# A change to a kernel

A Trainium2 kernel in raw Bass. Each change is traced through the code before it is run; then its result is given, and at the end why.

## The inputs

From the reference program:

~~~python
kernel_name = 'mk_metaformer_d4_conv_nhwc768_r4_90e6b5'
~~~

The reference program's inputs, by name, type and shape:

~~~text
x: float32 [1, 16, 16, 192]
L0_conv_wq: float32 [12, 16, 192]
L0_conv_bq: float32 [12, 16]
L0_conv_wk: float32 [12, 16, 192]
L0_conv_bk: float32 [12, 16]
L0_conv_wv: float32 [12, 16, 192]
L0_conv_bv: float32 [12, 16]
L0_conv_rel_pos_h: float32 [31, 16]
L0_conv_rel_pos_w: float32 [31, 16]
L0_conv_proj_w: float32 [192, 192]
L0_conv_proj_b: float32 [192]
L0_ffn_Wg: float32 [192, 8]
L0_ffn_W1: float32 [8, 192, 768]
L0_ffn_b1: float32 [8, 768]
L0_ffn_W2: float32 [8, 768, 192]
L0_ffn_b2: float32 [8, 192]
L1_conv_qkv_w: float32 [192, 576]
L1_conv_qkv_b: float32 [576]
L1_conv_proj_w: float32 [192, 192]
L1_conv_proj_b: float32 [192]
L1_conv_rel_pos_h: float32 [63, 16]
L1_conv_rel_pos_w: float32 [63, 16]
L1_ffn_Wr: float32 [192, 8]
L1_ffn_br: float32 [8]
L1_ffn_Wfc: float32 [8, 192, 768]
L1_ffn_bfc: float32 [8, 768]
L1_ffn_Wproj: float32 [8, 768, 192]
L1_ffn_bproj: float32 [8, 192]
L2_conv_qkv_w: float32 [192, 576]
L2_conv_qkv_b: float32 [576]
L2_conv_proj_w: float32 [192, 192]
L2_conv_proj_b: float32 [192]
L2_conv_rel_pos_h: float32 [63, 16]
L2_conv_rel_pos_w: float32 [63, 16]
L2_ffn_ln1_w: float32 [192]
L2_ffn_ln2_w: float32 [192]
L2_ffn_c_attn_w: float32 [576, 192]
L2_ffn_c_proj_w: float32 [192, 192]
L2_ffn_w_g: float32 [8, 192]
L2_ffn_c_fc: float32 [8, 192, 768]
L2_ffn_c_proj_e: float32 [8, 768, 192]
L3_conv_gate_w: float32 [8, 192]
L3_conv_w1: float32 [8, 768, 192]
L3_conv_b1: float32 [8, 768]
L3_conv_w2: float32 [8, 192, 768]
L3_conv_b2: float32 [8, 192]
L3_conv_ws1: float32 [768, 192]
L3_conv_bs1: float32 [768]
L3_conv_ws2: float32 [192, 768]
L3_conv_bs2: float32 [192]
L3_ffn_Wg_s: float32 [1, 192, 384]
L3_ffn_Wu_s: float32 [1, 192, 384]
L3_ffn_Wd_s: float32 [1, 384, 192]
L3_ffn_Wg_r: float32 [8, 192, 384]
L3_ffn_Wu_r: float32 [8, 192, 384]
L3_ffn_Wd_r: float32 [8, 384, 192]
L3_ffn_W_router: float32 [192, 8]
L3_ffn_expert_bias: float32 [8]
~~~

## The kernel

This version passes the check below. Parts that the changes do not touch are left out, as marked.

~~~python
from contextlib import ExitStack
import concourse.bass as bass
from concourse import mybir
F32 = mybir.dt.float32
F32R = mybir.dt.float32r
U32 = mybir.dt.uint32
ALU = mybir.AluOpType
ACT = mybir.ActivationFunctionType
AX = mybir.AxisListType
P = 128
SIDE = 16
T = SIDE * SIDE
TT = T // P
C = 192
KC = 2
CH = C // KC
CR = C - P
NH = 12
HD = C // NH
SLOT = 64
PAIRS = NH // 2
GROUPS = NH // 4
REL = 2 * SIDE - 1
RELS = 2 * REL
RELW = RELS * NH
RELH = RELW // KC
E = 8
HB = 3
SB = 2
# ... lines 30 to 32 left out
CONST = {}
# ... lines 34 to 36 left out
    CONST[_name] = slice(_at, _at + _n)
    _at += _n
CONST_W = _at
ATTN = (dict(rel=True, eps=1e-6), dict(rel=True, eps=1e-6), dict(rel=True, eps=1e-6), dict(rel=False, eps=1e-5))
# ... lines 41 to 52 left out
BLOCKS = (("attn", 0), ("moe", 0), ("attn", 1), ("moe", 1), ("attn", 2), ("attn", 3), ("moe", 2), ("moe", 3), ("moe", 4))
LN_WEIGHT = {("attn", 3): 0, ("moe", 2): 1}
def metaformer_kernel(nc, a, out):
    ctx = ExitStack()
    with ctx:
        def sb(name, shape, dt=F32):
            return ctx.enter_context(nc.sbuf_tensor(name, shape, dt))
        def sem(name):
# ... lines 61 to 67 stand in the diff
        minus_half = sb("minus_half", [P, TT])
        rstd = sb("rstd", [P, TT])
        xn = sb("xn", [P, TT, C + CR])
        xT = sb("xT", [P, KC, T])
        consts = sb("consts", [P, CONST_W])
        ident = consts[:, CONST["ident"]]
        wqkv = sb("wqkv", [CH, 4, KC, 3 * C])
# ... lines 75 to 108 stand in the diff
        b2 = sb("b2", [9, 3, C])
# ... lines 110 to 116 stand in the diff
        logits = sb("logits", [P, TT, E])
        top8 = sb("top8", [P, TT, 8])
        top_i = sb("top_i", [P, TT, 8], U32)
# ... lines 120 to 122 left out
        first = sb("first", [P, TT, E])
# ... lines 124 to 127 left out
        place = sb("place", [P, TT, E])
        gates = sb("gates", [P, TT, E + 1])
        gT = sb("gT", [E + 1, T])
        disp = probs[:, 0].rearrange("p t h k -> p t (h k)")
# ... lines 132 to 138 stand in the diff
        B_KT, B_QT = (0, 1, 2), (3, 4, 5)
        B_S, B_PT, B_O, B_PROJ = ((6, 7), (0, 1)), (2, 3), (4, 5, 4), (6, 7)
        B_H, B_Y, B_R, B_B2 = (0, 1, 2), (3, 4), 5, 6
        B_LN, B_WARM = (7, 6), 0
        B_XD, B_HP, B_HT, B_YP, B_SUM = (0, 1), ((0, 1), (2, 3)), (5, 6), 7, 4
        x_in, ident_in, c_in, wqkv0_in = sem("x_in"), sem("identity_in"), sem("consts_in"), sem("first_wqkv_in")
# ... lines 145 to 147 left out
        w2_in = [sem(f"expert_w2_in{s}") for s in range(8)]
        rel_out = [sem(f"rel_to_dram{t}") for t in range(TT)]
        rel_in = [sem(f"rel_from_dram{t}") for t in range(TT)]
# ... lines 151 to 157 stand in the diff
        qk_psum, k_ready = sem("qk_psum"), sem("k_ready")
        rel_psum, rel_dve, rel_act = sem("rel_psum"), sem("rel_copied_dve"), sem("rel_copied_act")
        q_ready, q_rel_ready, q_clear = sem("q_ready"), sem("q_rel_ready"), sem("q_rel_cleared")
        kw_psum, kw_act, kw_dve = sem("keys_w_psum"), sem("keys_w_act"), sem("keys_w_dve")
        v_psum, v_ready = sem("v_psum"), sem("v_ready")
        kT_psum, kT_dve, kT_act = sem("kT_psum"), sem("kT_dve"), sem("kT_act")
        qT_psum, qT_dve, qT_act = sem("qT_psum"), sem("qT_dve"), sem("qT_act")
        s_psum, nmax_ready, exp_ready = sem("scores_psum"), sem("nmax_ready"), sem("exp_ready")
# ... lines 166 to 168 left out
        proj_psum = sem("proj_psum")
# ... lines 170 to 191 left out
        def keys_of(n, t):
            return (t + 1) * P if n == 3 else T
        def scores_bank(n, p, t):
            return bank[B_S[p % 2][t]][:, :].rearrange("p (h k) -> p h k", h=2)[:, :, 0:keys_of(n, t)]
# ... lines 196 to 199 left out
        def rel_ap(i, t, along):
            step_h, step_w = SIDE * RELW, RELW
            if along == 0:
                first_at, step_h = t * (SIDE // TT) * NH, step_h + NH
            else:
                first_at, step_w = REL * NH, step_w + NH
            return bass.AP(scratch.tensor, i * T * RELW + t * P * RELW + first_at,
# ... lines 207 to 219 stand in the diff
            def load_expert(m, j, i):
                e = 2 * j + i
                s = e if m == 2 else (i + SHIFT[m]) % 2
                first = isinstance(j, int) and j == 0
                last = 2 * j + BASE[m] + i - 1
                two_slots = s < 2 and not (first and m in (0, 3))
                if s in (4, 5):
# ... lines 227 to 232 stand in the diff
                    sp.wait_ge(w1_lo_ready, 3 * last)
                n2 = a[f"M{m}_w2"].shape[2]
                sp.dma_start(w1[s][0:a[f"M{m}_w1"].shape[1], :], a[f"M{m}_w1"][bass.ds(e, 1)].rearrange("a p n -> (a p) n"))\
                    .then_inc(w1_in[s], 16)
                if two_slots:
                    sp.wait_ge(y_psum, 2 * last)
                sp.dma_start(w2[s][:, 0:n2], a[f"M{m}_w2"][bass.ds(e, 1)].rearrange("a p n -> (a p) n"))\
                    .then_inc(w2_in[s], 16)
            def load_attn(i):
                if i:
                    sp.dma_start(wqkv[:, i], a[f"A{i}_wqkv"]).then_inc(aw_in[i], 16)
                if ATTN[i]["rel"]:
                    sp.dma_start(bq_col[:, i], a[f"A{i}_bq"]).then_inc(aw_in[i], 16)
                    sp.dma_start(reltab[:, i], a[f"A{i}_reltab"]).then_inc(aw_in[i], 16)
                    sp.dma_start(bqkv[:, i], a[f"A{i}_bqkv"].partition_broadcast(P)).then_inc(aw_in[i], 16)
                    sp.dma_start(bproj[:, i], a[f"A{i}_bproj"].partition_broadcast(P)).then_inc(aw_in[i], 16)
                sp.dma_start(wproj[:, i], a[f"A{i}_wproj"]).then_inc(aw_in[i], 16)
            def load_small(m):
                sp.dma_start(wr[0:a[f"M{m}_wr"].shape[0], m], a[f"M{m}_wr"]).then_inc(mw_in[m], 16)
                if MOE[m]["rbias"]:
                    for t in range(TT):
                        sp.dma_start(rbias[:, m // 4, t], a[f"M{m}_rbias"].partition_broadcast(P)).then_inc(mw_in[m], 16)
                if MOE[m]["b"]:
                    n = MOE[m]["n"]
                    k = (0, 1, None, 2)[m]
                    sp.dma_start(b1[:, k, 0:n * 2 * HB], a[f"M{m}_b1"]).then_inc(mw_in[m], 16)
                    sp.dma_start(b2[0:n, k], a[f"M{m}_b2"]).then_inc(mw_in[m], 16)
# ... lines 260 to 267 stand in the diff
                    if ATTN[n]["rel"]:
                        for t in range(TT):
                            sp.wait_ge(rel_dve, TT * n + t + 1)
                            sp.wait_ge(rel_act, TT * n + t + 1)
                            offsets = sides(n) * REL
                            sp.dma_start(scratch[n, t * P:(t + 1) * P, 0:offsets * NH],
                                         relall[:, t, 0:offsets].rearrange("p r n -> p (r n)")).then_inc(rel_out[t], 16)
# ... lines 275 to 281 stand in the diff
                            load_expert(n, 0, i)
                        load_attn(n + 1)
                        load_small(n + 1)
                    elif n == 2:
# ... lines 286 to 288 left out
                        sp.dma_start(lnw[:, :, :], a["lnw"]).then_inc(mw_in[2], 16)
# ... lines 290 to 304 left out
            sp.wait_ge(acc_done, 2 * BASE[-1])
            sp.dma_start(out.rearrange("(t p) c -> p t c", p=P), x[:, :, :]).then_inc(y_out, 16)
            sp.wait_ge(y_out, 16)
        @block.gpsimd
        def _(pool):
            def ln(n):
# ... lines 311 to 337 stand in the diff
                        pool.wait_ge(rinv_ready, TT * g + t + 1)
                        keys = keys_of(n, t)
                        pr = probs[:, p % 2, t, :, 0:keys]
                        pool.tensor_tensor(pr, pr, rinv[:, p % 2, t].unsqueeze(2).broadcast_to([P, 2, keys]), ALU.mult)\
                            .then_inc(p_ready, 1)
            def split(m, j, i):
# ... lines 344 to 347 left out
                for b in range(SB):
# ... lines 349 to 353 left out
                    at = 2 * (HB - SB + b) * C
                    w = w2[s][:, at:at + 2 * C].rearrange("p (c n) -> p c n", c=2)
                    parts = w2_hl[:, 2 * b:2 * (b + 1)]
                    one = consts[:, CONST["ones"]][:, 0:1].unsqueeze(1).broadcast_to([P, 2, C])
                    pool.tensor_tensor(parts[:, :, 0], w, one, ALU.mult).then_inc(w2_hi_ready, 1)
                    pool.wait_ge(w2_hi_ready, SB * g + b + 1)
                    pool.tensor_tensor(parts[:, :, 1], w, parts[:, :, 0].bitcast(F32), ALU.subtract).then_inc(w2_lo_ready, 1)
            nln = 1
            for kind, n in BLOCKS:
                if kind == "attn":
                    if n == 3:
                        ln(nln)
                        nln += 1
                    if n > 0:
                        ln(nln)
                        nln += 1
                    attn(n)
# ... lines 371 to 391 left out
        def _(act):
            def x_transposed(k, weight):
                kind, n = BLOCKS[k]
                split_too = kind == "moe" and not MOE[n]["cap"]
                rows = P if split_too else CH
                for t in range(TT if split_too else 0):
                    act.wait_ge(xT_psum, TT * k + t + 1)
                    act.activation(xT_hi[:, :, t * P:(t + 1) * P], ln_bank(t, P), ACT.Copy).then_inc(xT_hi_ready, 1)
# ... lines 400 to 408 left out
            def attn(n):
                if ATTN[n]["rel"]:
                    for t in range(TT):
                        act.wait_ge(rel_psum, 4 * n + 2 * t + 2)
                        offsets = sides(n) * REL
                        act.activation(relall[:, t, 0:offsets, NH // 2:NH],
# ... lines 415 to 432 stand in the diff
                        for h in range(2):
                            act.activation(probs[:, p % 2, t, h, 0:keys_of(n, t)], scores_bank(n, p, t)[:, h], ACT.Exp,
                                           bias=nmax[:, p % 2, t, h:h + 1],
                                           accum_out=rsum[:, p % 2, t, h:h + 1]).then_inc(exp_ready, 1)
                def outputs(g):
                    act.wait_ge(o_psum, n * PAIRS + 2 * (g + 1))
                    act.activation(oT[:, g, :], bank[B_O[g]][:, 0:T], ACT.Copy).then_inc(o_ready, 1)
                exps(0)
                exps(1)
                for p in range(PAIRS):
                    act.wait_ge(pT_psum, n * PAIRS + p + 1)
                    act.activation(pT[:, p % 2, 0].rearrange("p h t -> p (h t)"), bank[B_PT[0]][:, :], ACT.Copy).then_inc(pT_act, 1)
# ... lines 445 to 449 left out
            def split(m, j, i, b):
# ... lines 451 to 453 left out
                act.activation(w1_cols(w1_hi, b), w1_cols(w1[s], b), ACT.Copy).then_inc(w1_hi_ready, 1)
            def places():
                act.wait_ge(xd_psum, 1)
                act.activation(xdT[:, 0], bank[B_XD[0]][0:CH, :], ACT.Copy, scale=lnw[:, 1, 0:1]).then_inc(xd_act, 1)
# ... lines 458 to 466 left out
                act.activation(combT[:, 2:4, :].rearrange("p a t -> p (a t)"), bank[B_HT[1]][:, :], ACT.Copy).then_inc(combT_act, 1)
                for ep in range(EP):
                    act.wait_ge(hpT_psum, 2 * ep + 1)
                    act.activation(hplaceT[:, 0:384], bank[B_HT[0]][:, 0:384], ACT.Copy).then_inc(hpT_act, 1)
                    if ep + 1 < EP:
                        gelu(ep + 1)
            def moe(m, k):
# ... lines 474 to 480 left out
                def expert(j, i, last=False):
                    g = BASE[m] + i
                    for b in range(HB):
                        act.wait_ge(h_psum, 3 * (2 * j + g) + b + 1)
                        if cfg["act"] == "glu":
                            act.activation(silu_g[:, b, :], bank[B_H[b]][:, 0:T], ACT.Silu).then_inc(silu_ready, 1)
# ... lines 487 to 489 left out
                        else:
                            kb = (0, 1, None, 2)[m]
                            for c in range(2):
                                at = (2 * j + i) * 2 * HB + 2 * b + c
# ... lines 494 to 506 left out
                if cfg["b"]:
                    kb = (0, 1, None, 2)[m]
                    act.wait_ge(gT_psum, kb + 1)
                    act.activation(gT[0:cfg["n"], :], bank[B_R][0:cfg["n"], T:2 * T], ACT.Copy).then_inc(gT_ready, 1)
                with act.Fori(1, looped(m)) as j:
                    for i in range(2):
                        expert(j, i)
                if cfg["n"] > E:
                    expert(E // 2, 0, last=True)
# ... lines 516 to 528 stand in the diff
                k += 1
        @block.tensor
        def _(pe):
            def x_transposed(k, n):
                wide = P if BLOCKS[k][0] == "moe" and BLOCKS[k][1] != 2 else CH
# ... lines 534 to 542 left out
            def stay_warm(times, b=B_WARM):
                for _ in range(times):
                    pe.matmul(bank[b][:, 0:T], warm[:, 0:P], warm[:, :], start=True, stop=True)
            def attn(n, k):
                if n == 0:
                    pe.wait_ge(wqkv0_in, 16)
                else:
                    pe.wait_ge(aw_in[n], 96 if ATTN[n]["rel"] else 32)
# ... lines 551 to 564 left out
                if ATTN[n]["rel"]:
# ... lines 566 to 568 left out
                    pe.wait_ge(qTs_ready, 2 * (n + 1))
                    for t in range(TT):
                        for h in range(KC):
# ... lines 572 to 577 stand in the diff
                        ins = pe.matmul(bank[B_QK[t]][:, 0:2 * C], xT[0:CH, c, t * P:(t + 1) * P], wqkv[:, n, c, 0:2 * C],
                                        start=(c == 0), stop=(c == KC - 1))
                    ins.then_inc(qk_psum, 1)
                if not ATTN[n]["rel"]:
                    values(0, 1)
                if n == 0:
                    pe.wait_ge(rel_dve, TT)
                    pe.wait_ge(rel_act, TT)
                    for i in range(4):
                        half, key_rows = i // 2, range(i % 2 * (SIDE // 2), (i % 2 + 1) * (SIDE // 2))
                        for kh in key_rows:
                            tokens = qTs[:, half, :].rearrange("p (h w) -> p w h", w=SIDE)[:, kh, :]
# ... lines 590 to 641 stand in the diff
                        ins = pe.matmul(bank[B_PROJ[t]][:, 0:C], oT[:, g, t * P:(t + 1) * P], wproj[:, n, g, :],
                                        start=(g == 0), stop=(g == GROUPS - 1))
                        if g == GROUPS - 1:
                            ins.then_inc(proj_psum, 1)
                scores(0)
                scores(1)
                def probs_transposed(p):
                    if p:
                        pe.wait_ge(pT_act, n * PAIRS + p)
                        pe.wait_ge(pT_dve, n * PAIRS + p)
                    for t in range(TT):
                        if p == 0 and t == 0:
                            pe.wait_ge(p_ready_dve, n + 1)
                        else:
                            pe.wait_ge(p_ready, (TT * PAIRS - 1) * n + TT * p + t)
# ... lines 657 to 661 left out
                def values_summed(p):
                    pe.wait_ge(pT_act, n * PAIRS + p + 1)
                    pe.wait_ge(pT_dve, n * PAIRS + p + 1)
                    if p == 4:
                        pe.wait_ge(o_ready, GROUPS * n + 1)
                    for kt in range(TT):
                        for h in range(2):
                            row = 32 * ((2 * p + h) % 4)
                            first_q = kt * P if n == 3 else 0
                            ins = pe.matmul(bank[B_O[p // 2]][row:row + 32, first_q:T], v_st[:, kt, 2 * p + h, :],
# ... lines 672 to 684 stand in the diff
                        scores(p + 2)
                    probs_transposed(p)
                    values_summed(p - 1)
                    if p + 2 >= PAIRS:
                        project(p + 2 - PAIRS)
                values_summed(PAIRS - 1)
                project(GROUPS - 1)
            def places():
# ... lines 693 to 721 left out
                def add(ep):
# ... lines 723 to 770 left out
            def moe(m, k):
                cfg = MOE[m]
                pe.wait_ge(mw_in[m], {0: 48, 1: 80, 2: 32, 3: 48, 4: 48}[m])
                def router():
                    pe.wait_ge(xT_act, k + 1)
                    pe.wait_ge(xT_dve, k + 1)
                    for t in range(TT):
                        for c in range(KC):
                            rows = CH if cfg["cap"] else (P, CR)[c]
# ... lines 780 to 782 left out
                def expert(j, i):
# ... lines 784 to 789 left out
                    for b in range(HB):
# ... lines 791 to 793 left out
                        for c2 in range(2):
                            at = (2 * b + c2) * P
# ... lines 796 to 863 left out
        def _(dve):
            own = [0]
            def then(ins):
                own[0] += 1
                ins.then_inc(dve_own, 1)
            def settle():
                dve.wait_ge(dve_own, own[0])
            def ln(n, src, eps, dst=xn, twice=False, m=None, src_at=None):
# ... lines 872 to 879 left out
                dve.tensor_scalar(var_eps[:, :], moments[:, :, 1], eps, None, ALU.add).then_inc(var_ready, 1)
# ... lines 881 to 890 left out
            def x_transposed(k, weight):
                kind, n = BLOCKS[k]
                split_too = kind == "moe" and not MOE[n]["cap"]
                rows = P if split_too else CH
# ... lines 895 to 904 left out
                if weight is None:
                    ins = dve.tensor_copy(xT[0:rows, :, P:T], ln_bank(1, rows))
                ins.then_inc(xT_dve, 1)
            def attn(n):
                src = tln if n == 3 else x
                scale = float(HD) ** -0.5
# ... lines 911 to 924 stand in the diff
                        vp = bank[B_V][:, t * C:(t + 1) * C].rearrange(heads, h=NH)
                        if ATTN[n]["rel"]:
                            ins = dve.tensor_tensor(v_st[:, t, :, 0:HD], vp, bqkv[:, n, 2 * C:3 * C].rearrange(heads, h=NH), ALU.add)
                        else:
                            ins = dve.tensor_copy(v_st[:, t, :, 0:HD], vp)
                    ins.then_inc(v_ready, 1)
                if ATTN[n]["rel"]:
                    for t in range(TT):
                        dve.wait_ge(rel_psum, 4 * n + 2 * t + 1)
                        offsets = sides(n) * REL
                        dve.tensor_copy(relall[:, t, 0:offsets, 0:NH // 2],
                                        bank[B_REL[2 * t]][:, 0:offsets * NH // 2].rearrange("p (r n) -> p r n", n=NH // 2))\
                            .then_inc(rel_dve, 1)
# ... lines 938 to 977 stand in the diff
                        s = scores_bank(n, p, t)
                        if n == 3:
                            mask = consts[:, CONST["causal"]].unsqueeze(1).broadcast_to([P, 2, P])
# ... lines 981 to 984 left out
                def recip(p, t):
                    dve.wait_ge(exp_ready, 4 * (n * PAIRS + p) + 2 * (t + 1))
# ... lines 987 to 990 left out
                dve.wait_ge(rinv_ready, TT * n * PAIRS + 1)
# ... lines 992 to 997 left out
                for p in range(PAIRS):
# ... lines 999 to 1003 left out
                    dve.wait_ge(pT_psum, n * PAIRS + p + 1)
# ... lines 1005 to 1010 left out
                at = []
                for t in range(TT):
                    dve.wait_ge(proj_psum, TT * n + t + 1)
# ... lines 1014 to 1021 left out
            def moe(m):
# ... lines 1023 to 1035 left out
                dve.tensor_scalar(nmax_l[:, :], top8[:, :, 0], -1.0, None, ALU.mult).then_inc(negm_ready, 1)
# ... lines 1037 to 1078 left out
                def hidden(j, i, last=False):
                    for b in range(HB):
# ... lines 1081 to 1084 left out
                        if cfg["split2"] and b >= HB - SB:
                            part = b - (HB - SB)
                            sb2 = 2 * part
                            dve.wait_ge(h_ready, 3 * (2 * j + BASE[m] + i) + b + 1)
                            dve.tensor_copy(hid_hi[:, sb2:sb2 + 2, :], hid[:, 2 * b:2 * b + 2, :]).then_inc(hid_hi_ready, 1)
                            dve.wait_ge(hid_hi_ready, SB * (2 * j + BASE[m] + i) + part + 1)
                            dve.tensor_tensor(hid_lo[:, sb2:sb2 + 2, :], hid[:, 2 * b:2 * b + 2, :],
                                              hid_hi[:, sb2:sb2 + 2, :].bitcast(F32), ALU.subtract).then_inc(hid_lo_ready, 1)
# ... lines 1093 to 1096 left out
                def add(j, i):
                    g = BASE[m] + i
                    for t in range(TT if cfg["split2"] else 0):
                        dve.wait_ge(y_psum, 2 * (2 * j + g) + t + 1)
                        dve.scalar_tensor_tensor(x[:, t, :], bank[B_Y[t]][:, C:2 * C], gates[:, t, bass.ds(2 * j + i, 1)],
                                                 x[:, t, :], ALU.mult, ALU.add).then_inc(acc_part, 1)
                    for t in range(TT):
# ... lines 1104 to 1106 left out
                        dve.scalar_tensor_tensor(x[:, t, :], bank[B_Y[t]][:, 0:C], gates[:, t, bass.ds(2 * j + i, 1)],
                                                 x[:, t, :], ALU.mult, ALU.add).then_inc(acc_done, 1)
                if cfg["cap"]:
# ... lines 1110 to 1112 left out
                    dve.tensor_scalar(xdT[:, 1], bank[B_XD[1]][0:CH, :], lnw[:, 1, 1:2], None, ALU.mult).then_inc(xd_dve, 1)
                    dve.wait_ge(combT_psum, 1)
                    dve.tensor_copy(combT[:, 0:2, :].rearrange("p a t -> p (a t)"), bank[B_HT[0]][:, :]).then_inc(combT_dve, 1)
                    for ep in range(EP):
                        dve.wait_ge(hpT_psum, 2 * ep + 2)
                        dve.tensor_copy(hplaceT[:, 384:768], bank[B_HT[1]][:, 0:384]).then_inc(hpT_dve, 1)
                        dve.wait_ge(yp_psum, ep + 1)
                        dve.tensor_copy(yplace[:, :], bank[B_YP][:, 0:C]).then_inc(yp_ready, 1)
# ... lines 1121 to 1146 left out
            nln, at = 0, None
            for k, (kind, n) in enumerate(BLOCKS):
# ... lines 1149 to 1162 left out
                at = (attn if kind == "attn" else moe)(n)
def _layout(i):
    import numpy as np
    def rows(w):
# ... lines 1167 to 1174 left out
        both = np.concatenate([th[:REL], tw if n else tw[::-1]], 0).T
# ... lines 1176 to 1202 left out
    w1 = [i["L0_ffn_W1"], i["L1_ffn_Wfc"], i["L2_ffn_c_fc"],
          np.concatenate([i["L3_conv_w1"], i["L3_conv_ws1"][None]], 0).transpose(0, 2, 1)]
    w2 = [i["L0_ffn_W2"], i["L1_ffn_Wproj"], i["L2_ffn_c_proj_e"],
# ... lines 1206 to 1230 left out
    row = (tok[:, None] // SIDE == np.arange(SIDE)).astype(np.float32)
# ... lines 1232 to 1250 left out
~~~

## The check

Each version is built for the chip and then run in the instruction-level simulator with its race detector on. The run must end, and the outputs must be finite and agree with the reference within bounds. A version can fail by a data race, a semaphore race, a deadlock, NaN or inf, wrong values, a read of memory that it has not written, or a refusal by the build. The simulator fills memory that was never written with NaN and refuses most reads of bytes that still belong to an earlier tile.

## Change 1, to the kernel above

~~~diff
--- before.py
+++ after.py
@@ -61,7 +61,7 @@
             return ctx.enter_context(nc.semaphore(name))
         x = sb("x", [P, TT, C])
         tln = sb("tln", [P, TT, C])
-        xb = sb("xb", [P, TT, C])
+        xb = tln
         stats = sb("stats", [P, TT, 6])
         moments = sb("moments", [P, TT, 2])
         var_eps = sb("var_eps", [P, TT])
@@ -75,34 +75,40 @@
         wproj = sb("wproj", [P, 4, GROUPS, C])
         bqkv = sb("bqkv", [P, 3, 3 * C])
         bproj = sb("bproj", [P, 3, C])
-        bq4 = sb("bq4", [P, 3, C])
+        bq4 = sb("bq4", [P, C])
         bq_col = sb("bq_col", [CH, 3, KC])
         reltab = sb("reltab", [CH, 3, RELH])
-        qTs = sb("qTs", [CH, KC, T])
-        relall = sb("relall", [P, TT, RELS, NH])
-        rel = sb("rel", [P, TT, 2, SIDE, NH])
-        q_st = sb("q_st", [P, TT, NH, SLOT])
-        k_st = sb("k_st", [P, TT, NH, SLOT])
+        att_out = sb("att_out", [P, GROUPS * T + KC * T])
+        oT = att_out[:, 0:GROUPS * T].rearrange("p (g t) -> p g t", g=GROUPS)
+        kf = att_out[:, 0:TT * C].rearrange("p (t c) -> p t c", t=TT)
+        qf = att_out[:, TT * C:2 * TT * C].rearrange("p (t c) -> p t c", t=TT)
+        qTs = att_out[0:CH, GROUPS * T:].rearrange("p (k t) -> p k t", k=KC)
+        att_rel = sb("att_rel", [P, KC * 768 + 768])
+        relall = att_rel[:, 0:TT * RELW].rearrange("p (t r n) -> p t r n", t=TT, r=RELS)
+        rel = att_rel[:, TT * RELW:TT * RELW + TT * 2 * SIDE * NH].rearrange("p (t a r n) -> p t a r n", t=TT, a=2, r=SIDE)
+        q_st = sb("q_st", [P, TT, NH, SLOT], F32R)
+        k_st = sb("k_st", [P, TT, NH, SLOT], F32R)
+        hid = sb("hid", [P, 2 * HB, T])
+        hot_st = hid[:, 0].rearrange("p (t r) -> p t r", t=TT)
+        hotT = sb("hotT", [P, T])
         v_st = sb("v_st", [P, TT, NH, 32])
-        qT = sb("qT", [P, PAIRS, T])
-        kT = sb("kT", [P, PAIRS, 2, T])
-        hplace = sb("hplace", [P, 768])
-        yplace = sb("yplace", [P, C])
+        qT = sb("qT", [P, PAIRS, 2, T], F32R)
+        kT = sb("kT", [P, PAIRS, 2, T], F32R)
+        hplace = att_rel[:, KC * 768:]
+        yplace = bproj[:, 0]
         nmax = sb("nmax", [P, 2, TT, 2])
         rsum = sb("rsum", [P, 2, TT, 2])
         rinv = sb("rinv", [P, 2, TT, 2])
         warm = sb("warm", [P, T])
         probs = sb("probs", [P, 2, TT, 2, T])
         pT = sb("pT", [P, 2, TT, 2, T])
-        oT = sb("oT", [P, GROUPS, T])
         w1 = [sb(f"w1_{s}", [P, KC * 768]) for s in range(4)]
         w2 = [sb(f"w2_{s}", [P, 2 * HB * C]) for s in range(4)]
         w1 += [wqkv[:, :, :, :].rearrange("p i c n -> p (i c n)")[:, k * KC * 768:(k + 1) * KC * 768] for k in range(2)]
         w2 += [wproj[:, :, :, :].rearrange("p i g n -> p (i g n)")[:, 0:2 * HB * C],
                bqkv[:, :, :].rearrange("p i n -> p (i n)")[:, 0:2 * HB * C]]
-        w1 += [kT[:, :, :, :].rearrange("p a h t -> p (a h t)")[:, k * KC * 768:(k + 1) * KC * 768] for k in range(2)]
-        w2 += [qT[:, :, :].rearrange("p a t -> p (a t)")[:, 0:2 * HB * C],
-               relall[:, :, :, :].rearrange("p t r n -> p (t r n)")[:, 0:2 * HB * C]]
+        w1 += [hid[:, :, :].rearrange("p c t -> p (c t)"), att_rel[:, 0:KC * 768]]
+        w2 += [wproj[:, :, :, :].rearrange("p i g n -> p (i g n)")[:, 2 * HB * C:4 * HB * C], att_out[:, 0:2 * HB * C]]
         wr = sb("wr", [P, 5, KC, E])
         rbias = sb("rbias", [P, 2, TT, E])
         b1 = sb("b1", [P, 3, 9 * 2 * HB])
@@ -110,7 +116,6 @@
         lnw = sb("lnw", [CH, 2, KC])
         w1_hi, w1_lo = sb("w1_hi", [P, KC, 768], F32R), sb("w1_lo", [P, KC, 768], F32R)
         xT_hi, xT_lo = sb("xT_hi", [P, KC, T], F32R), sb("xT_lo", [P, T], F32R)
-        hid = sb("hid", [P, 2 * HB, T])
         hid_hi, hid_lo = sb("hid_hi", [P, SC, T], F32R), sb("hid_lo", [P, SC, T], F32R)
         w2_hl = sb("w2_hl", [P, SC, 2, C], F32R)
         silu_g = sb("silu_g", [P, HB, T])
@@ -132,7 +137,7 @@
         comb = probs[:, 1].rearrange("p t h k -> p t (h k)")
         combT = pT[:, 0].rearrange("p t h k -> p (t h) k")
         xdT = pT[0:CH, 1].rearrange("p t h k -> p t (h k)")
-        hplaceT = hid[:, 0:HB, :].rearrange("p c t -> p (c t)")
+        hplaceT = silu_g[:, :, :].rearrange("p c t -> p (c t)")
         scratch = nc.dram_tensor("rel_scratch", [3, T, RELW], F32, kind="Internal").ap()
         bank = [ctx.enter_context(nc.psum_tensor(f"bank{i}", [P, 512], F32)) for i in range(8)]
         B_QT0, B_QK, B_REL, B_V = (0, 2), (1, 2), (3, 4, 5, 6), 7
@@ -151,7 +156,10 @@
         y_out = sem("result_out")
         dve_own, minus_half_ready = sem("dve_own"), sem("minus_half_ready")
         pool_ready, warm_ready = sem("pool_constants_ready"), sem("warm_up_operand_ready")
-        kst_ready = sem("k_onehots_ready")
+        hot_ready, hot_psum, hotT_ready = sem("onehots_staged"), sem("onehotsT_psum"), sem("onehotsT_copied")
+        rowhot_ready, k_hi_ready, q_hi_ready, rel_hi_ready = sem("rowhots_staged"), sem("k_high_ready"), sem("q_high_ready"), sem("rel_high_ready")
+        f_ready = sem("qk_full_ready")
+        qr_psum, qr_dve, qr_act = sem("rel_rows_psum"), sem("rel_rows_dve"), sem("rel_rows_act")
         var_ready, rstd_ready, xn_ready = sem("var_ready"), sem("rstd_ready"), sem("xn_ready")
         xT_psum, xT_act, xT_dve = sem("xT_psum"), sem("xT_act"), sem("xT_dve")
         qTs_psum, qTs_ready = sem("qTs_psum"), sem("qTs_ready")
@@ -207,13 +215,18 @@
                            [[step_h, SIDE // TT], [step_w, SIDE], [1, SIDE * NH]])
         def sides(n):
             return 1 if n == 0 else 2
-        def rel_copies(n, t):
-            return sum(TT * sides(i) for i in range(n)) + (t + 1) * sides(n)
         def kw_bank(i, row):
             return bank[B_REL[i]][row:row + SIDE, 0:3 * P].rearrange("p (a k) -> p a k", a=3)
-        def kw_rows(i, head):
-            row = head * SLOT + HD + SIDE
+        def kw_rows(i, head, row):
             return kT[row:row + SIDE, 3 * (i // 2):3 * (i // 2) + 3, head, (i % 2) * P:(i % 2 + 1) * P]
+        def rel_row(head):
+            return SLOT * (1 - head)
+        def high_low(tile, t):
+            return tile[:, t].rearrange("p n (g s) -> p n g s", s=HD)
+        def rel_slots(t, part, first):
+            return q_st[:, t].rearrange("p (a h) s -> p a h s", h=2)[:, :, ::-1, part * 32 + first * SIDE:part * 32 + 2 * SIDE]
+        def rel_values(t, first):
+            return rel[:, t, first:2].rearrange("p a r n -> p (a r) n").rearrange("p s (a h) -> p a h s", h=2)
         block = ctx.enter_context(nc.Block())
         @block.sync
         def _(sp):
@@ -227,6 +240,7 @@
                     sp.wait_ge(qk_psum, 3 * TT)
                 elif s in (6, 7):
                     sp.wait_ge(s_psum, len(ATTN) * PAIRS * TT)
+                    sp.wait_ge(proj_psum, len(ATTN) * TT)
                 elif m == 3 and first:
                     sp.wait_ge(yp_psum, 1)
                 elif two_slots:
@@ -260,8 +274,8 @@
             sp.dma_start(x[:, :, :], a["x"].rearrange("(t p) c -> p t c", p=P)).then_inc(x_in, 16)
             sp.dma_start(ident, a["consts"][:, CONST["ident"]]).then_inc(ident_in, 16)
             sp.dma_start(wqkv[:, 0], a["A0_wqkv"]).then_inc(wqkv0_in, 16)
+            sp.dma_start(consts[:, P:], a["consts"][:, P:]).then_inc(c_in, 16)
             load_attn(0)
-            sp.dma_start(consts[:, P:], a["consts"][:, P:]).then_inc(c_in, 16)
             load_small(0)
             for kind, n in BLOCKS:
                 if kind == "attn":
@@ -275,7 +289,7 @@
                         for t in range(TT):
                             sp.wait_ge(rel_out[t], 16 * (n + 1))
                             for along in range(sides(n)):
-                                sp.dma_start(rel[:, t, along].rearrange("p r n -> p (r n)"), rel_ap(n, t, along))\
+                                sp.dma_start(rel[:, t, 1 - along].rearrange("p r n -> p (r n)"), rel_ap(n, t, along))\
                                     .then_inc(rel_in[t], 16)
                     if n < 2:
                         for i in range(2):
@@ -311,27 +325,32 @@
                 pool.wait_ge(var_ready, n + 1)
                 pool.tensor_tensor(rstd[:, :], var_eps[:, :], minus_half[:, :], ALU.pow).then_inc(rstd_ready, 1)
             pool.memset(minus_half[:, :], -0.5).then_inc(minus_half_ready, 1)
-            pool.memset(q_st[:, :, :, :], 0.0).then_inc(pool_ready, 1)
+            pool.memset(k_st[:, :, :, 3 * HD:SLOT].bitcast(F32), 0.0).then_inc(pool_ready, 1)
+            pool.memset(q_st[:, :, :, 3 * HD:SLOT].bitcast(F32), 0.0).then_inc(pool_ready, 1)
+            pool.memset(v_st[:, :, :, :], 0.0).then_inc(pool_ready, 1)
+            pool.memset(gates[:, :, E:E + 1], 1.0).then_inc(pool_ready, 1)
             pool.wait_ge(minus_half_ready, 1)
             ln(0)
             pool.wait_ge(xn_ready, TT)
-            pool.memset(k_st[:, :, :, :], 0.0).then_inc(pool_ready, 1)
-            pool.memset(v_st[:, :, :, :], 0.0).then_inc(pool_ready, 1)
-            pool.memset(kT[:, :, :, :], 0.0).then_inc(pool_ready, 1)
-            pool.memset(gates[:, :, E:E + 1], 1.0).then_inc(pool_ready, 1)
             pool.wait_ge(c_in, 16)
-            pool.wait_ge(pool_ready, 2)
+            onehot = consts[:, CONST["onehot"]].rearrange("p (t a r) -> p t a r", t=TT, a=2)
             for t in range(TT):
-                at = CONST["onehot"].start + t * 2 * SIDE
-                oh = consts[:, at:at + 2 * SIDE].unsqueeze(1).broadcast_to([P, NH, 2 * SIDE])
-                pool.tensor_copy(k_st[:, t, :, HD:HD + 2 * SIDE], oh).then_inc(kst_ready, 1)
-                at = CONST["rowhot"].start + t * SIDE
-                oh = consts[:, at:at + SIDE].unsqueeze(1).broadcast_to([P, NH, SIDE])
-                pool.tensor_copy(q_st[:, t, :, HD + SIDE:HD + 2 * SIDE], oh).then_inc(kst_ready, 1)
+                for along in range(2):
+                    oh = onehot[:, t, 1 - along].unsqueeze(1).broadcast_to([P, 4, SIDE])
+                    pool.tensor_copy(hot_st[:, t].rearrange("p (g a r) -> p g a r", g=4, a=2)[:, :, along], oh).then_inc(hot_ready, 1)
             def attn(n):
+                if n == 0:
+                    pool.wait_ge(qT_psum, 3)
+                    for t in range(TT):
+                        at = CONST["rowhot"].start + t * SIDE
+                        for part in range(2):
+                            oh = consts[:, at:at + SIDE].unsqueeze(1).broadcast_to([P, NH, SIDE])
+                            pool.tensor_copy(q_st[:, t, :, part * 32:part * 32 + SIDE], oh).then_inc(rowhot_ready, 1)
                 if not ATTN[n]["rel"]:
-                    pool.wait_ge(qT_psum, 3 * n)
-                    pool.memset(q_st[:, :, :, HD:HD + 2 * SIDE], 0.0).then_inc(q_clear, 1)
+                    pool.wait_ge(s_psum, n * PAIRS * TT)
+                    for head in range(2):
+                        row = rel_row(head)
+                        pool.memset(qT[row:row + SLOT, :, head, :].bitcast(F32), 0.0).then_inc(q_clear, 1)
                 for p in range(PAIRS):
                     g = n * PAIRS + p
                     for t in range(1 if p == 0 else 0, TT):
@@ -415,18 +434,37 @@
                                        bank[B_REL[2 * t + 1]][:, 0:offsets * NH // 2].rearrange("p (r n) -> p r n", n=NH // 2),
                                        ACT.Copy).then_inc(rel_act, 1)
                 if n == 0:
-                    act.wait_ge(pool_ready, 4)
+                    act.wait_ge(pool_ready, 2)
+                for t in range(TT):
+                    act.wait_ge(f_ready, 2 * (TT * n + t) + 1)
+                    act.activation(high_low(k_st, t)[:, :, 0:3:2], kf[:, t].rearrange("p (n d) -> p n d", n=NH).unsqueeze(2)
+                                   .broadcast_to([P, NH, 2, HD]), ACT.Copy).then_inc(k_hi_ready, 1)
+                    act.wait_ge(f_ready, 2 * (TT * n + t) + 2)
+                    act.activation(high_low(q_st, t)[:, :, 0:2], qf[:, t].rearrange("p (n d) -> p n d", n=NH).unsqueeze(2)
+                                   .broadcast_to([P, NH, 2, HD]), ACT.Copy).then_inc(q_hi_ready, 1)
+                if n == 0:
+                    act.wait_ge(hotT_ready, 3)
                     for i in range(4):
                         act.wait_ge(kw_psum, i + 1)
-                        act.activation(kw_rows(i, 0), kw_bank(i, HD + SIDE), ACT.Copy).then_inc(kw_act, 1)
-                rows = HD + SIDE if n == 0 else SLOT
+                        for head in range(2):
+                            row = rel_row(head)
+                            act.activation(kw_rows(i, head, row), kw_bank(i, row), ACT.Copy).then_inc(kw_act, 1)
                 for b in range(3):
                     act.wait_ge(kT_psum, 3 * n + b + 1)
-                    act.activation(kT[0:rows, 2 * b:2 * b + 2, 0, :],
-                                   bank[B_KT[b]][0:rows, :].rearrange("p (a t) -> p a t", a=2), ACT.Copy).then_inc(kT_act, 1)
-                for b in (0, 2):
+                    act.activation(kT[0:SLOT, 2 * b:2 * b + 2, 0, :],
+                                   bank[B_KT[b]][0:SLOT, :].rearrange("p (a t) -> p a t", a=2), ACT.Copy).then_inc(kT_act, 1)
+                for b in range(3):
                     act.wait_ge(qT_psum, 3 * n + b + 1)
-                    act.activation(qT[:, 2 * b:2 * b + 2, :].rearrange("p a t -> p (a t)"), bank[B_QT[b]][:, :], ACT.Copy).then_inc(qT_act, 1)
+                    act.activation(qT[0:SLOT, 2 * b:2 * b + 2, 0, :],
+                                   bank[B_QT[b]][0:SLOT, :].rearrange("p (a t) -> p a t", a=2), ACT.Copy).then_inc(qT_act, 1)
+                if ATTN[n]["rel"]:
+                    for t in range(TT):
+                        act.wait_ge(rel_in[t], 16 * sum(sides(i) for i in range(n + 1)))
+                        act.activation(rel_slots(t, 0, 2 - sides(n)), rel_values(t, 2 - sides(n)), ACT.Copy).then_inc(rel_hi_ready, 1)
+                    for b in range(3):
+                        act.wait_ge(qr_psum, 3 * n + b + 1)
+                        act.activation(qT[0:SLOT, 2 * b:2 * b + 2, 1, :],
+                                       bank[B_KT[b]][0:SLOT, :].rearrange("p (a t) -> p a t", a=2), ACT.Copy).then_inc(qr_act, 1)
                 def exps(p):
                     for t in range(TT):
                         act.wait_ge(nmax_ready, 2 * (n * PAIRS + p) + t + 1)
@@ -516,13 +554,26 @@
                 else:
                     expert(E // 2 - 1, 0)
                     expert(E // 2 - 1, 1, last=True)
+            def onehot_rows(src):
+                for head in range(2):
+                    row = rel_row(head)
+                    act.activation(kT[row:row + SLOT, :, head, :], src[row:row + SLOT, :].unsqueeze(1).broadcast_to([SLOT, PAIRS, T]),
+                                   ACT.Copy).then_inc(hotT_ready, 1)
             k = 0
             for kind, n in BLOCKS:
                 if kind == "moe" and n != 2:
                     for b in range(HB):
                         split(n, 0, 0, b)
+                if (kind, n) == ("attn", 1):
+                    act.wait_ge(s_psum, PAIRS * TT)
+                    act.wait_ge(hotT_ready, 3)
+                    onehot_rows(hotT)
                 x_transposed(k, LN_WEIGHT.get((kind, n)))
                 if kind == "attn":
+                    if n == 0:
+                        act.wait_ge(hot_psum, 1)
+                        onehot_rows(bank[B_QT0[0]][:, T:2 * T])
+                        act.activation(hotT[:, :], bank[B_QT0[0]][:, T:2 * T], ACT.Copy).then_inc(hotT_ready, 1)
                     attn(n)
                 else:
                     moe(n, k)
@@ -572,6 +623,11 @@
                             cols = sides(n) * REL * NH // 2
                             pe.matmul(bank[B_REL[2 * t + h]][:, 0:cols], qTs[:, h, t * P:(t + 1) * P], reltab[:, n, 0:cols],
                                       start=True, stop=True).then_inc(rel_psum, 1)
+                    if n == 0:
+                        pe.wait_ge(hot_ready, 2 * TT)
+                        for t in range(TT):
+                            ins = pe.transpose(bank[B_QT0[0]][:, T + t * P:T + (t + 1) * P], hot_st[:, t, :], ident)
+                        ins.then_inc(hot_psum, 1)
                     values(1)
                 for t in range(TT):
                     for c in range(KC):
@@ -590,52 +646,70 @@
                             offsets = reltab[:, 0, (REL + SIDE - 1 - kh) * NH // 2:(REL + 2 * SIDE - 1 - kh) * NH // 2]\
                                 .rearrange("p (r a h) -> p h r a", r=SIDE, h=2)
                             for head in range(2):
-                                row = head * SLOT + HD + SIDE
+                                row = rel_row(head)
                                 at = (kh - key_rows[0]) * SIDE
                                 ins = pe.matmul(kw_bank(i, row)[:, :, at:at + SIDE].rearrange("p a k -> p k a"), tokens,
                                                 offsets[:, head], start=True, stop=True)
                         ins.then_inc(kw_psum, 1)
                 if n == 0:
-                    pe.wait_ge(kst_ready, 2 * TT)
+                    pe.wait_ge(pool_ready, 2)
+                    pe.wait_ge(hotT_ready, 3)
                 pe.wait_ge(k_ready, TT * (n + 1))
                 for b in range(3):
-                    if b == 1:
-                        pe.wait_ge(q_ready, TT * (n + 1))
                     for p in range(2):
                         for t in range(TT):
                             h = 2 * (2 * b + p)
                             ins = pe.transpose(bank[B_KT[b]][:, p * T + t * P:p * T + (t + 1) * P],
-                                               k_st[:, t, h:h + 2, :].rearrange("p h s -> p (h s)"), ident)
+                                               k_st[:, t, h:h + 2, :].rearrange("p h s -> p (h s)").bitcast(F32), ident)
                     ins.then_inc(kT_psum, 1)
-                pe.wait_ge(v_ready, n + 1)
-                stay_warm(3 if n < 3 else 0, B_V)
                 if n == 0:
-                    pe.wait_ge(kw_act, 4)
-                    pe.wait_ge(kw_dve, 4)
-                if ATTN[n]["rel"]:
-                    pe.wait_ge(q_rel_ready, rel_copies(n, TT - 1))
-                else:
-                    pe.wait_ge(q_clear, 1)
+                    pe.wait_ge(kw_act, 8)
+                    pe.wait_ge(kw_dve, 8)
+                pe.wait_ge(q_ready, TT * (n + 1))
                 for b in range(3):
                     for p in range(2):
                         for t in range(TT):
                             h = 2 * (2 * b + p)
                             ins = pe.transpose(bank[B_QT[b]][:, p * T + t * P:p * T + (t + 1) * P],
-                                               q_st[:, t, h:h + 2, :].rearrange("p h s -> p (h s)"), ident)
+                                               q_st[:, t, h:h + 2, :].rearrange("p h s -> p (h s)").bitcast(F32), ident)
                     ins.then_inc(qT_psum, 1)
+                pe.wait_ge(v_ready, n + 1)
+                stay_warm(3 if n < 3 else 0, B_V)
+                if ATTN[n]["rel"]:
+                    pe.wait_ge(kT_act, 3 * (n + 1))
+                    pe.wait_ge(kT_dve, 3 * (n + 1))
+                    if n == 0:
+                        pe.wait_ge(rowhot_ready, 2 * TT)
+                    for t in range(TT):
+                        pe.wait_ge(q_rel_ready, TT * n + t + 1)
+                        for b in range(3):
+                            for p in range(2):
+                                h = 2 * (2 * b + p)
+                                ins = pe.transpose(bank[B_KT[b]][:, p * T + t * P:p * T + (t + 1) * P],
+                                                   q_st[:, t, h:h + 2, :].rearrange("p h s -> p (h s)").bitcast(F32), ident)
+                            if t == TT - 1:
+                                ins.then_inc(qr_psum, 1)
+                else:
+                    pe.wait_ge(q_clear, 2)
                 def scores(p):
                     b = p // 2
                     if p == 0:
                         pe.wait_ge(kT_act, 3 * (n + 1))
                         pe.wait_ge(kT_dve, 3 * (n + 1))
-                        pe.wait_ge(qT_act, 2 * n + 1)
-                    if p == 2:
-                        pe.wait_ge(qT_dve, n + 1)
-                    if p == 4:
-                        pe.wait_ge(qT_act, 2 * n + 2)
-                    for t in range(TT):
-                        pe.matmul(scores_bank(n, p, t), qT[:, p, t * P:(t + 1) * P], kT[:, p, :, 0:keys_of(n, t)],
-                                  start=True, stop=True).then_inc(s_psum, 1)
+                        if n < 2:
+                            pe.wait_ge(hotT_ready, 3 + 2 * n)
+                    if p % 2 == 0:
+                        pe.wait_ge(qT_act, 3 * n + b + 1)
+                        pe.wait_ge(qT_dve, 3 * n + b + 1)
+                    if p < 3 and ATTN[n]["rel"]:
+                        ready = (1, 2, 3)[p]
+                        pe.wait_ge(qr_act, 3 * n + ready)
+                        pe.wait_ge(qr_dve, 3 * n + ready)
+                    for t in range(TT):
+                        for h in range(2):
+                            ins = pe.matmul(scores_bank(n, p, t)[:, h], qT[:, p, h, t * P:(t + 1) * P], kT[:, p, h, 0:keys_of(n, t)],
+                                            start=True, stop=True)
+                        ins.then_inc(s_psum, 1)
                 def project(g):
                     pe.wait_ge(o_ready, GROUPS * n + g + 1)
                     for t in range(TT):
@@ -672,13 +746,16 @@
                                             pT[:, p % 2, kt, h, first_q:T], start=(kt == 0), stop=(kt == TT - 1),
                                             skip_group_check=(n == 3))
                     ins.then_inc(o_psum, 1)
-                pe.wait_ge(qT_dve, n + 1)
+                pe.wait_ge(qT_act, 3 * (n + 1))
+                pe.wait_ge(qT_dve, 3 * (n + 1))
+                if ATTN[n]["rel"]:
+                    pe.wait_ge(qr_act, 3 * (n + 1))
+                    pe.wait_ge(qr_dve, 3 * (n + 1))
                 stay_warm(2 if n == 3 else 1, B_PT[0])
                 for p in range(PAIRS):
                     if p == 0:
                         probs_transposed(0)
                         scores(2)
-                        pe.wait_ge(qT_act, 2 * n + 2)
                         continue
                     if p + 2 < PAIRS:
                         pe.wait_ge(p_ready, (TT * PAIRS - 1) * n + TT * p + 1)
@@ -911,14 +988,14 @@
                 heads = "p (h d) -> p h d"
                 if ATTN[n]["rel"]:
                     dve.wait_ge(aw_in[n], 96 if n else 80)
-                    then(dve.tensor_scalar(bq4[:, n, :], bqkv[:, n, 0:C], scale, None, ALU.mult))
+                    then(dve.tensor_scalar(bq4[:, :], bqkv[:, n, 0:C], scale, None, ALU.mult))
                     for h in range(KC):
                         dve.wait_ge(qTs_psum, KC * n + h + 1)
                         dve.tensor_scalar(qTs[:, h, :], bank[B_QT0[h]][0:CH, 0:T], bq_col[:, n, h:h + 1], None, ALU.add)\
                             .then_inc(qTs_ready, 1)
                     settle()
                 if n == 0:
-                    dve.wait_ge(pool_ready, 5)
+                    dve.wait_ge(pool_ready, 4)
                 def values():
                     dve.wait_ge(v_psum, TT * (n + 1))
                     for t in range(TT):
@@ -938,40 +1015,50 @@
                     values()
                 for t in range(TT):
                     dve.wait_ge(qk_psum, TT * n + t + 1)
-                    kp = bank[B_QK[t]][:, C:2 * C].rearrange(heads, h=NH)
+                    kp, qp = bank[B_QK[t]][:, C:2 * C], bank[B_QK[t]][:, 0:C]
                     if ATTN[n]["rel"]:
-                        ins = dve.tensor_tensor(k_st[:, t, :, 0:HD], kp, bqkv[:, n, C:2 * C].rearrange(heads, h=NH), ALU.add)
+                        dve.tensor_tensor(kf[:, t], kp, bqkv[:, n, C:2 * C], ALU.add).then_inc(f_ready, 1)
+                        dve.scalar_tensor_tensor(qf[:, t], qp, scale, bq4[:, :], ALU.mult, ALU.add).then_inc(f_ready, 1)
                     else:
-                        ins = dve.tensor_copy(k_st[:, t, :, 0:HD], kp)
-                    ins.then_inc(k_ready, 1)
-                for t in range(TT):
-                    qp = bank[B_QK[t]][:, 0:C].rearrange(heads, h=NH)
-                    if ATTN[n]["rel"]:
-                        ins = dve.scalar_tensor_tensor(q_st[:, t, :, 0:HD], qp, scale, bq4[:, n, :].rearrange(heads, h=NH),
-                                                       ALU.mult, ALU.add)
-                    else:
-                        ins = dve.tensor_scalar(q_st[:, t, :, 0:HD], qp, scale, None, ALU.mult)
-                    ins.then_inc(q_ready, 1)
+                        dve.tensor_copy(kf[:, t], kp).then_inc(f_ready, 1)
+                        dve.tensor_scalar(qf[:, t], qp, scale, None, ALU.mult).then_inc(f_ready, 1)
+                    dve.wait_ge(f_ready, 2 * (TT * n + t) + 2)
+                    dve.wait_ge(k_hi_ready, TT * n + t + 1)
+                    dve.tensor_tensor(high_low(k_st, t)[:, :, 1], kf[:, t].rearrange(heads, h=NH),
+                                      high_low(k_st, t)[:, :, 0].bitcast(F32), ALU.subtract).then_inc(k_ready, 1)
+                    dve.wait_ge(q_hi_ready, TT * n + t + 1)
+                    dve.tensor_tensor(high_low(q_st, t)[:, :, 2], qf[:, t].rearrange(heads, h=NH),
+                                      high_low(q_st, t)[:, :, 0].bitcast(F32), ALU.subtract).then_inc(q_ready, 1)
                 if not ATTN[n]["rel"]:
                     values()
+                if n == 0:
+                    dve.wait_ge(hotT_ready, 3)
                 for i in range(4 if n == 0 else 0):
-                    dve.wait_ge(kw_psum, i + 1)
-                    dve.tensor_copy(kw_rows(i, 1), kw_bank(i, SLOT + HD + SIDE)).then_inc(kw_dve, 1)
-                rows = HD + SIDE if n == 0 else SLOT
+                    for head in range(2):
+                        row = rel_row(head)
+                        dve.wait_ge(kw_act, 2 * i + head + 1)
+                        dve.tensor_tensor(kw_rows(i, head, row + 32), kw_bank(i, row), kw_rows(i, head, row).bitcast(F32), ALU.subtract)\
+                            .then_inc(kw_dve, 1)
                 for b in range(3):
                     dve.wait_ge(kT_psum, 3 * n + b + 1)
-                    dve.tensor_copy(kT[SLOT:SLOT + rows, 2 * b:2 * b + 2, 1, :],
-                                    bank[B_KT[b]][SLOT:SLOT + rows, :].rearrange("p (a t) -> p a t", a=2)).then_inc(kT_dve, 1)
-                for t in range(TT if ATTN[n]["rel"] else 0):
-                    dve.wait_ge(rel_in[t], 16 * sum(sides(i) for i in range(n + 1)))
-                    for along in range(sides(n)):
-                        dve.tensor_copy(q_st[:, t, :, HD + along * SIDE:HD + (along + 1) * SIDE],
-                                        rel[:, t, along].rearrange("p r n -> p n r")).then_inc(q_rel_ready, 1)
+                    dve.tensor_copy(kT[SLOT:P, 2 * b:2 * b + 2, 1, :],
+                                    bank[B_KT[b]][SLOT:P, :].rearrange("p (a t) -> p a t", a=2)).then_inc(kT_dve, 1)
+                for b in range(3):
+                    dve.wait_ge(qT_psum, 3 * n + b + 1)
+                    dve.tensor_copy(qT[SLOT:P, 2 * b:2 * b + 2, 1, :],
+                                    bank[B_QT[b]][SLOT:P, :].rearrange("p (a t) -> p a t", a=2)).then_inc(qT_dve, 1)
                 if ATTN[n]["rel"]:
                     for t in range(TT):
                         then(dve.tensor_tensor(xb[:, t, :], src[:, t, :], bproj[:, n, :], ALU.add))
-                dve.wait_ge(qT_psum, 3 * n + 2)
-                dve.tensor_copy(qT[:, 2:4, :].rearrange("p a t -> p (a t)"), bank[B_QT[1]][:, :]).then_inc(qT_dve, 1)
+                if ATTN[n]["rel"]:
+                    for t in range(TT):
+                        dve.wait_ge(rel_hi_ready, TT * n + t + 1)
+                        dve.tensor_tensor(rel_slots(t, 1, 2 - sides(n)), rel_values(t, 2 - sides(n)),
+                                          rel_slots(t, 0, 2 - sides(n)).bitcast(F32), ALU.subtract).then_inc(q_rel_ready, 1)
+                    for b in range(3):
+                        dve.wait_ge(qr_psum, 3 * n + b + 1)
+                        dve.tensor_copy(qT[SLOT:P, 2 * b:2 * b + 2, 0, :],
+                                        bank[B_KT[b]][SLOT:P, :].rearrange("p (a t) -> p a t", a=2)).then_inc(qr_dve, 1)
                 def row_max(p, *tiles):
                     for t in tiles or range(TT):
                         dve.wait_ge(s_psum, 2 * (n * PAIRS + p) + t + 1)
~~~

### Trace

1. Hunks in order.
- `xb = tln` aliases the two.
- `bq4` loses its layer axis. `oT`, `kf`, `qf` and `qTs` go into `att_out`; `relall`, `rel` and `hplace` go into `att_rel`. `q_st`, `k_st`, `qT` and `kT` become F32R, and `qT` doubles. `hot_st` is `hid[:, 0]`, `hotT` is new, `yplace = bproj[:, 0]`. Expert slots 6 and 7 move.
- `hid` moves up; `hplaceT` aliases `silu_g`.
- New semaphores and new helpers `rel_row`, `high_low`, `rel_slots`, `rel_values`.
- SP: a `proj_psum` wait for slots 6 and 7, an earlier consts load, `rel[:, t, 1 - along]`.
- Pool: narrower memsets, `hot_st` copies, rowhot copies after `qT_psum` 3, a `qT` clear for n = 3.
- ACT: high parts of k, q and rel; kw, kT, qT and qr copies; `onehot_rows`.
- PE: hot transposes into bank 0, a second q transpose round into `B_KT`, scores per head.
- DVE: `kf`, `qf`, low parts, half-partition copies.

2. Space, in words per partition. Saved: xb 384, bq4 384, k-side buffers unchanged, yplace 192. qTs plus oT is 1280 before and after. relall 1488, rel 768 and hplace 768 total 3024 and become 2304, saving 720. Added: qT 1536 and hotT 256. Net +112 words, which is small.

3. Operand legality. The memsets use `.bitcast(F32)` on F32R tiles, the Pool copies write F32R `q_st` from F32, and the transposes read through `.bitcast(F32)`. The Trainium skill does not say that any of these is refused. `rel_slots` steps -1 over h in a free dimension, three free dims [6, 2, s]. The kw subtract has one PSUM input and one SBUF input, both starting at `row` (64 or 0), with output at `row + 32` (96 or 32), all quadrant starts. `onehot_rows` spans 64 partitions from 64 or 0. No Pool operand is in PSUM.

4. Semaphore counts. `pool_ready` gets four increments: k_st, q_st, v_st, gates. The waits are 2 (ACT, PE) and 4 (DVE), and both are reachable. `hot_ready` gets 2·2 = 4, `rowhot_ready` 2·2 = 4, `kw_act` and `kw_dve` 8 each. `hotT_ready` reaches 3 at n = 0 and 5 at n = 1, matching `3 + 2 * n`. `f_ready` gets two per (n, t). `qr_psum` gets 3 per rel layer, n = 0..2. `q_clear` gets 2. Every count agrees with its wait.

5. Is there a cycle? Pool n = 0 waits on `qT_psum` 3, which needs `q_ready` 2 and `kw_dve` 8. DVE reaches those after `k_hi_ready`, `q_hi_ready`, `hotT_ready` and `kw_act`. ACT gives `hotT_ready` after `hot_psum`, which PE raises before the qk matmuls, with only `hot_ready` in front. ACT's `rel_in` wait comes after its qT copies, and the DRAM round trip depends only on `rel_dve` and `rel_act`. No cycle is visible.

6. Bank 0 on the hot path. `B_QT0 = (0, 2)`. PE waits on `qTs_ready` 2 before the rel matmuls, so DVE has finished reading `bank[0][0:CH, 0:T]` before the transposes into columns 256:512. ACT then reads bank 0 three times. The next printed PE write to bank 0 is kT b = 0, behind `pe.wait_ge(hotT_ready, 3)`. `values` uses bank 7, qk uses banks 1 and 2, kw uses banks 3 to 6. This closes.

7. Banks 1 and 2 before the kT transposes. The removed line is `if b == 1: pe.wait_ge(q_ready, ...)`. Now `k_ready` 2 is raised by the t = 1 subtract, which follows `dve.wait_ge(f_ready, 4)`, so all PSUM reads of qp and kp are complete. Closed by that wait.

8. Banks 3 to 6, kw. For i = 0, ACT reads bank 3 rows 64:80 (head 0, `kw_act` 1), then rows 0:16 (head 1, `kw_act` 2). DVE waits on `kw_act` 1 and reads bank 3 rows 64:80 while ACT may be reading rows 0:16. The Trainium skill, "PSUM — Partial Sum Buffer", states that collisions are per bank and 32-partition quadrant, and that different quadrants run clean. Quadrants 2 and 0 differ. For head 1, DVE starts after ACT has left that bank. The qT transposes wait on `kw_act` 8 and `kw_dve` 8. The kT and qT copies split ACT 0:64 against DVE 64:128, which are disjoint quadrants.

9. `kf` and `qf` over `oT`. `kf` is columns 0:384 and `qf` 384:768, exactly oT's 768. In layer n+1, DVE writes `kf` after it has waited on `proj_psum` of layer n, so the oT reads are done. ACT writes `oT` after `o_psum`, far downstream of `k_ready` and `q_ready`. `qTs` at 768:1280 is disjoint.

10. `q_st` reuse. Round one holds columns 0:16 hi, 16:32 hi, 32:48 lo, 48:64 zero or leftover. The rel writes overwrite these after the PE reads: Pool waits on `qT_psum` 3, ACT has waited on `qT_psum` 3n+3 in its qT loop, and DVE likewise. For n = 0, `first = 1`: the rel slots are 16:32 and 48:64, rowhot is 0:16 and 32:48, disjoint. In layer 1, columns 48:64 hold finite rel lows, and they meet k_st columns 48:64, which stay zero. The products are q_hi·k_hi, q_hi·k_lo, q_lo·k_hi, matching k groups 0, 1, 2 = hi, lo, hi. The next layer's ACT write to `q_st` follows its own `qr_psum` wait.

11. The rel rows. The `::-1` puts head 0's rel data in the odd slot, rows 64:128 after the transpose. DVE copies these to `qT[SLOT:P, ..., 0]`, and `rel_row(0) = 64` agrees. `hot_st` repeats [onehot 1, onehot 0] four times, matching `rel[:, t, 1 - along]`: along 0 sits at side 1, against `onehot[:, t, 0]`. For n = 0, kw hi at rows +0:16 and lo at +32:48 meet rowhot twice. All 128 rows of kT and qT are written before the scores. At n = 1, `onehot_rows(hotT)` restores the rows after `s_psum` 12.

12. The qr round into banks 0 to 2 waits on `kT_act` and `kT_dve`. `scores(1)` writes banks 0 and 1 and waits on qr 3n+2, which covers b = 0 and 1. `stay_warm` on bank 2 waits on qr 3(n+1). `B_O` banks 4 and 5 are covered by qT 3(n+1). `scores(0)` writes banks 6 and 7, where kw and v reads are finished. At n = 3 the Pool clear waits on `s_psum` 36 and touches only the rel rows, disjoint from the ACT and DVE copies.

13. Aliases with MoE. `xb = tln`: xb is used in rel layers 0 to 2, and tln is the source at n = 3. The lines that read xb and write tln are left out. Slot 6 (`hid`, wproj 1152:2304, which holds layers 1 to 3) and slot 7 (`att_rel[0:1536]`, `att_out[0:1152]`) load after `s_psum` 48 and `proj_psum` 8, so all wproj and oT reads are done. `hplace` at 1536:2304 clears w1[7]. `hplaceT` left `hid` for `silu_g`. The lines for MoE 3 that write `hid` again after the MoE 2 reads are left out. `hot_st` is read by PE in layer 0, before any `hid` write. `yplace` overwrites `bproj[:, 0]`, last read in layer 0.

14. Same-engine neighbours. The DVE subtract of k_st group 1 reads group 0 behind `k_hi_ready`, and `kf` behind `f_ready`. In layer n+1, the `bq4` rewrite follows many waits downstream of `f_ready`, and `settle()` precedes its read. ACT's kw write over the onehot rows is behind `act.wait_ge(hotT_ready, 3)`, and DVE's is behind the same wait. The three `hotT_ready` increments come from one engine, and waits use only the totals 3 and 5.

15. No printed line gives a certain fault. The riskiest new accesses are the concurrent ACT and DVE reads of a kw bank, closed by `dve.wait_ge(kw_act, 2 * i + head + 1)` with distinct quadrants, and the slot 6 and 7 loads, closed by `sp.wait_ge(proj_psum, len(ATTN) * TT)`. A build refusal over F32R producers, or a race in omitted lines, remains possible. The forecast is a pass.

Verdict before the run: it passes the check (chance of passing: 62 in 100).

### Result

The version failed with a data race.

~~~text
RaceCondition: Serialization hazard (Pool instruction with Q7 core 4 writing SBUF partitions 64-79 then Pool instruction with Q7 core 0 writing SBUF partitions 64-79): the earlier instruction is Pool instruction #122 and engine Pool is only synchronized with Pool instructions through #121 when the current instruction issues; two Q7 cores both reading, or both writing, the same 16 SBUF partitions at the same time can corrupt data and hang the Pool engine (seen on trn2 hardware). Make the Pool engine wait for the earlier instruction's completion before it issues the current one.
Earlier instruction:
I-600 :  PL TensorTensor wait:S[var_ready]>=7 out=[dt.float32@rstd_set:[[2, 128], [1, 2]]] in=[dt.float32@var_eps_set:[[2, 128], [1, 2]], dt.float32@minus_half_set:[[2, 128], [1, 2]]] op=AluOpType.pow  update:S[rstd_ready]++1
Current instruction:
I-602 :  PL Memset wait:S[scores_psum]>=36 out=[dt.float32@qT_set+196608:[[3072, 64], [512, 6], [1, 256]]] mode=Const constant=0  update:S[q_rel_cleared]++1
~~~

## Trying a fix

The message pairs two Pool writes on partitions 64-79. Earlier, I-600, instruction #122, is the `ALU.pow` that closes `ln`: it covers 128 partitions, so core 4 writes 64-79. Current, I-602, is the first `q_clear` memset: 196608 / 3072 = 64, its start partition, so core 0 writes 64-79. Its wait, `scores_psum` 36, belongs to layer 2 and says nothing of the pow; Pool knows only through #121. Change 1 set this off by replacing the 128-partition clear with `qT[row:row + SLOT]` at row 64. One repair is to have the pow's completion before that memset. In `attn(3)`, `nln` is 7, the count the last pow raises in `rstd_ready`. The row 0 memset is disjoint from the first, and later probs multiplies follow `q_clear` 2 through scores and `rinv_ready`.

~~~diff
--- before.py
+++ after.py
@@ -349,4 +349,5 @@
                 if not ATTN[n]["rel"]:
                     pool.wait_ge(s_psum, n * PAIRS * TT)
+                    pool.wait_ge(rstd_ready, nln)
                     for head in range(2):
                         row = rel_row(head)
~~~

The new wait holds the row 64 memset until the seventh pow has completed, so core 4 is done with partitions 64-79 before core 0 writes them. The pow needs only `var_ready` 7 and not `q_clear`, so no cycle arises, and the next increment of `rstd_ready` is issued after the wait. No space is added. The remaining risk is a hidden fault in layer 3 or in the MoE blocks with the moved slots, whose lines are partly left out; a pass is likelier. Chance of passing: 78 in 100.

The patched version passed the check.

The run confirms that waiting for the pow before the row 64 memset closes the reported race, and it showed no further fault; the patched version was not run on a chip. The value 7 of `nln` rests partly on left-out Pool lines of the MoE blocks; the message's `var_ready` 7 on the pow bears it out. The path from `q_clear` to the probs multiplies also passes through a left-out line, the one that raises `rinv_ready`. The patch cures the fault and keeps all of change 1. It gives up only the overlap of `ln`'s last pow with the `qT` clears. No other printed Pool instruction starts at a partition above 0.

## Why change 1 failed

The deciding rule comes from the message: two Q7 cores must not both write, or both read, the same 16 partitions at once. The Trainium skill, "GPSIMD Engine Reference", agrees that consecutive Pool instructions are no barrier between cores. Before the change, the `q_st` clear spanned all 128 partitions, so each core kept its own. On a chip, whether the two cores meet depends on timing; the message reports corruption and hangs seen on trn2.

The trace in hindsight. Step 12 closed the clear on bytes alone: it "waits on `s_psum` 36 and touches only the rel rows, disjoint from the ACT and DVE copies". It looked at the tensor's other users and not at the Pool instruction in front. Step 14, "Same-engine neighbours", visited DVE and ACT and never Pool. Step 3 checked Pool operands for dtype and for PSUM, not for their partition range.

The printed code showed both facts. The Pool loop runs `ln(nln)` directly before `attn(n)`, and the new memset starts at partition 64, where the memset it replaced covered all 128. The failing version prints no `rstd_ready` wait between them.

Step 13 has a wrong count: a layer of `wproj` is 3 × 192 = 576 words, so 1152:2304 holds layers 2 and 3, not 1 to 3. The `proj_psum` 8 wait still covers it. Step 5's "with only `hot_ready` in front" is false too: `pe.wait_ge(qTs_ready, 2 * (n + 1))` also stands before the hot transposes, as step 6 uses, and it adds no cycle. Step 15's "No printed line gives a certain fault" is false: both Pool lines of the reported pair are printed, and the race did not need the omitted lines.

To carry over. In a Pool compute instruction the Q7 cores are counted from the operand's start partition. When two Pool instructions both write, or both read, the same 16 partitions from operands with different start partitions, different cores may serve them, even in different tensors. Check then that Pool issues the later one only after a wait, direct or through other engines, that covers the earlier one's completion, or after an explicit drain of Pool between the two.
